# A change to a kernel

A Trainium2 kernel in Tile for eight cores. Each change is traced through the code before it is run; then its result is given, and at the end why.

## The inputs

From the reference program:

~~~python
kernel_name = 'mk_flamingo_gated_d1_seqx_r4_825e32'
~~~

The reference program's inputs, by name, type and shape, before any split over the cores:

~~~text
x: bfloat16 [4, 512, 512]
ctx_1024: bfloat16 [4, 512, 256]
g_xattn: bfloat16 [1]
g_ffn: bfloat16 [1]
L0_xattn_Wq: bfloat16 [128, 256]
L0_xattn_bq: bfloat16 [128]
L0_xattn_Wk: bfloat16 [128, 256]
L0_xattn_bk: bfloat16 [128]
L0_ffn_W_up: bfloat16 [2048, 512]
L0_ffn_W_gate: bfloat16 [2048, 512]
L0_ffn_W_down: bfloat16 [512, 2048]
~~~

## The kernel

This version passes the check below.

~~~python
import concourse.bass as bass
import concourse.tile as tile
from concourse import mybir
from concourse.libnrt import PhysicalAddress, get_dma_mask_from_physical, logical_to_physical_core_id
F32 = mybir.dt.float32
BF16 = mybir.dt.bfloat16
U16 = mybir.dt.uint16
ALU = mybir.AluOpType
ACT = mybir.ActivationFunctionType
AX = mybir.AxisListType
ET = mybir.EngineType
G8 = [list(range(8))]
NW = 2048 * 512
def input_shard_spec():
    b = ("core_a", "core_b")
    e = ("core_a", "core_b", "hbm")
    return {
        "x": (b, "hbm", None),
        "ctx_1024": (b, None, None),
        "L0_ffn_W_up": (e, None),
        "L0_ffn_W_gate": (e, None),
        "L0_ffn_W_down": (None, e),
    }
def kernel(tc, ins, outs):
    with (
        tc.sbuf_pool(name="sb", bufs=1) as sb,
        tc.psum_pool(name="ps", bufs=1) as pp,
        tc.manual_schedule(engines={ET.PE, ET.Activation, ET.DVE, ET.Pool, ET.SP}),
    ):
        _body(tc, ins, outs, sb, pp)
def _body(tc, ins, outs, sb, pp):
    nc = tc.nc
    V, S, PE = nc.vector, nc.scalar, nc.tensor
    out = outs[0][:, :, :].flatten_outer_dims()
    x_in = ins["x"][:, :, :].flatten_outer_dims()
    ctx_in = ins["ctx_1024"][:, :, :].flatten_outer_dims()
    def T(shape, dt, name):
        return sb.tile(shape, dt, name=name)
    def PB(k, shape, dt=F32):
        return pp.tile(shape, dt, name=f"bank{k}", tag=f"bank{k}")
    wraw = T([128, 3, 1024], BF16, "wraw")
    xs = T([128, 2, 512], BF16, "xs")
    cs = T([128, 4, 256], BF16, "cs")
    wqk = T([128, 2, 256], BF16, "wqk")
    bqk = T([128, 2], BF16, "bqk")
    gg = T([128, 2], BF16, "gg")
    nc.sync.dma_start(out=cs[:], in_=ctx_in.rearrange("(t p) c -> p t c", p=128))
    nc.sync.dma_start(out=wqk[:, 1], in_=ins["L0_xattn_Wk"][:, :])
    nc.sync.dma_start(out=wqk[:, 0], in_=ins["L0_xattn_Wq"][:, :])
    nc.sync.dma_start(out=wraw[:, 0].rearrange("p (j d) -> p j d", j=2), in_=ins["L0_ffn_W_up"][:, :].rearrange("(j p) d -> p j d", p=128))
    nc.sync.dma_start(out=bqk[:, 0:1], in_=ins["L0_xattn_bq"][:].unsqueeze(1))
    nc.sync.dma_start(out=bqk[:, 1:2], in_=ins["L0_xattn_bk"][:].unsqueeze(1))
    nc.sync.dma_start(out=xs[:], in_=x_in.rearrange("(t p) d -> p t d", p=128))
    nc.sync.dma_start(out=wraw[:, 1].rearrange("p (j d) -> p j d", j=2), in_=ins["L0_ffn_W_gate"][:, :].rearrange("(j p) d -> p j d", p=128))
    nc.sync.dma_start(out=gg[:, 0:1], in_=ins["g_xattn"][:].unsqueeze(0).to_broadcast([128, 1]))
    nc.sync.dma_start(out=gg[:, 1:2], in_=ins["g_ffn"][:].unsqueeze(0).to_broadcast([128, 1]))
    nc.sync.dma_start(out=wraw[:, 2].rearrange("p (t e) -> p t e", t=4), in_=ins["L0_ffn_W_down"][:, :].rearrange("(t p) e -> p t e", p=128))
    S.preload_act_table_set("natural_log_exp_and_others")
    stat_all = T([128, 8, 2], F32, "stat_all")
    stat_d = T([128, 8, 2], F32, "stat_d")
    w_all = [[T([128, 8, 4, 128], BF16, f"w_all{m}{j}") for j in range(2)] for m in range(2)]
    wd_all = [T([128, 8, 512], BF16, f"wd_all{j}") for j in range(2)]
    o_all = [T([128, 8, n], BF16, f"o_all{k}") for k, n in enumerate((256, 256, 256, 256))]
    zw = T([128, 128], BF16, "zw")
    nc.vector.memset(zw[:], 0.0)
    with tc.collective(
        replica_groups=G8,
        shared_outs=[stat_all[:], stat_d[:]] + [w_all[m][j][:] for m in range(2) for j in range(2)] + [t[:] for t in wd_all] + [t[:] for t in o_all],
        sems=12,
    ) as cc:
        def bcast(k, dst, src, pat="R p f -> S p R f"):
            n = cc.remote_dma_broadcast_einops(dst, src, remote_sem=cc.sems[k], repeat=pat)
            cc.wait_inc(cc.sems[k], n, acquire=[dst])
        ident = T([128, 128], BF16, "ident")
        V.memset(ident[:], 1.0)
        nc.gpsimd.affine_select(out=ident[:], in_=ident[:], compare_op=ALU.is_equal, fill=0.0, base=0, pattern=[[-1, 128]], channel_multiplier=1)
        identx = T([128, 130], BF16, "identx")
        nc.gpsimd.tensor_copy(identx[:, 0:128], ident[:])
        nc.gpsimd.memset(identx[:, 128:130], 1.0 / 512)
        onesb = T([128, 128], BF16, "onesb")
        V.memset(onesb[:], 1.0)
        invd = T([128, 128], BF16, "invd")
        V.memset(invd[:], 1.0 / 512)
        ones = T([128, 128], F32, "ones")
        V.memset(ones[:], 1.0)
        pst = T([128, 4], F32, "pst")
        V.memset(pst[:], 0.0)
        c192 = T([128, 1], F32, "c192")
        V.memset(c192[:], 192.0)
        eps = T([128, 1], F32, "eps")
        V.memset(eps[:], 1e-5)
        wmp = PB(1, [128, 128])
        def warm(n, o=wmp[:]):
            for _ in range(n):
                PE.matmul(o, zw[:], zw[:], start=True, stop=True)
        warm(23)
        cT = T([128, 2, 512], BF16, "cT")
        pc = [PB(3, [128, 512], BF16), PB(4, [128, 512], BF16)]
        for c in range(2):
            for t in range(4):
                PE.transpose(pc[c][:, t * 128:(t + 1) * 128], cs[:, t, c * 128:(c + 1) * 128], ident[:])
        wqkT = T([128, 2, 2, 128], BF16, "wqkT")
        pw = [PB(2, [128, 2, 128], BF16), PB(7, [128, 2, 128], BF16)]
        for m in (1, 0):
            for c in range(2):
                PE.transpose(pw[m][:, c], wqk[:, m, c * 128:(c + 1) * 128], ident[:])
        S.copy(cT[:, 0], pc[0][:])
        V.tensor_copy(cT[:, 1], pc[1][:])
        S.copy(wqkT[:, 1], pw[1][:])
        V.tensor_copy(wqkT[:, 0], pw[0][:])
        bqf = T([128, 2], F32, "bqf")
        V.tensor_copy(bqf[:], bqk[:])
        tg = T([128, 2], F32, "tg")
        warm(6)
        B = [5, 6, 3, 4]
        qkT = T([128, 2, 512], BF16, "qkT")
        pq = [[PB(B[2 - 2 * m + n], [128, 256]) for n in range(2)] for m in range(2)]
        for m in (1, 0):
            for n in range(2):
                for c in range(2):
                    PE.matmul(pq[m][n][:], wqkT[:, m, c], cT[:, c, n * 256:(n + 1) * 256], start=(c == 0), stop=(c == 1))
        wabs = T([128, 3, 1024], U16, "wabs")
        wTp = [None] * 3
        def w_abs(m):
            V.tensor_scalar(out=wabs[:, m], in0=wraw[:, m].bitcast(U16), scalar1=0x7FFF, scalar2=None, op0=ALU.bitwise_and)
        def w_transpose(m, bank):
            wTp[m] = PB(bank, [128, 1024], BF16)
            for j in range(2):
                for t in range(4):
                    if m < 2:
                        src = wraw[:, m].rearrange("p (j d) -> p j d", j=2)[:, j, t * 128:(t + 1) * 128]
                    else:
                        src = wraw[:, 2].rearrange("p (t e) -> p t e", t=4)[:, t, j * 128:(j + 1) * 128]
                    PE.transpose(wTp[m][:, (j * 4 + t) * 128:(j * 4 + t + 1) * 128], src, ident[:])
        def w_sum(m, o=None):
            o = misc[:, m:m + 1] if o is None else o
            for k in range(8):
                PE.matmul(o, wabs[:, m, k * 128:(k + 1) * 128].bitcast(BF16), onesb[:, 0:1], start=(k == 0), stop=(k == 7))
        pxt = PB(2, [128, 4, 256], BF16)
        for t in range(2):
            for j in range(4):
                PE.transpose(pxt[:, j, t * 128:(t + 1) * 128], xs[:, t, j * 128:(j + 1) * 128], ident[:])
        S.activation(out=wabs[:, 0].bitcast(BF16), in_=wraw[:, 0], func=ACT.Abs, accum_out=pst[:, 0:1])
        misc = PB(7, [128, 512])
        for m in (1, 0):
            S.activation(out=qkT[:, m, 0:256], in_=pq[m][0][:], func=ACT.Identity, bias=bqf[:, m:m + 1])
            V.tensor_scalar(out=qkT[:, m, 256:512], in0=pq[m][1][:], scalar1=bqf[:, m:m + 1], scalar2=None, op0=ALU.add)
            if m == 1:
                w_abs(1)
                w_sum(1)
        S.activation(out=tg[:], in_=gg[:], func=ACT.Exp, scale=2.0)
        xT = T([128, 4, 256], BF16, "xT")
        S.copy(xT[:], pxt[:])
        V.tensor_scalar(out=tg[:], in0=tg[:], scalar1=1.0, scalar2=None, op0=ALU.add)
        V.tensor_copy(pst[:, 1:2], misc[:, 1:2])
        bcast(0, stat_all[:], pst[:, 0:2])
        V.reciprocal(tg[:], tg[:])
        P = T([128, 4, 512], BF16, "P")
        PT = T([128, 4, 4, 128], BF16, "PT")
        nmx = T([128, 4], F32, "nmx")
        Z = T([128, 4], F32, "Z")
        dc = T([128, 4], F32, "dc")
        D = T([128, 4, 130], BF16, "D")
        pe = [None] * 4
        def energy(i):
            pe[i] = PB(B[i], [128, 512])
            PE.matmul(pe[i][:], qkT[:, 0, i * 128:(i + 1) * 128], qkT[:, 1], start=True, stop=True)
        def rowmax(i):
            V.tensor_reduce(out=nmx[:, i:i + 1], in_=pe[i][:], axis=AX.X, op=ALU.max, negate=True)
        def expo(i):
            S.activation(out=P[:, i], in_=pe[i][:], func=ACT.Exp, bias=nmx[:, i:i + 1], accum_out=Z[:, i:i + 1])
        def recip(i):
            V.reciprocal(dc[:, i:i + 1], Z[:, i:i + 1])
        def diag(i):
            V.tensor_scalar(out=D[:, i], in0=identx[:], scalar1=dc[:, i:i + 1], scalar2=tg[:, 0:1], op0=ALU.mult, op1=ALU.mult)
        def ptrans(i, pt):
            for j in range(4):
                PE.matmul(pt[:, j], P[:, i, j * 128:(j + 1) * 128], D[:, i, 0:128], start=True, stop=True)
            for j in range(4):
                PE.matmul(misc[:, 64 + j * 4 + i:65 + j * 4 + i], P[:, i, j * 128:(j + 1) * 128], D[:, i, 128:129], start=True, stop=True)
        def pevac(i, pt, eng):
            if eng is V:
                V.tensor_copy(PT[:, :, i], pt[:])
            else:
                S.copy(PT[:, :, i], pt[:])
        scl = T([128, 4], F32, "scl")
        inv = T([128, 4], F32, "inv")
        qa = [T([128, 512], BF16, f"qa{k}") for k in range(6)]
        qw = [T([128, 512], BF16, f"qw{k}") for k in range(6)]
        def q_round(m, j, eng):
            k = m * 2 + j
            src = wTp[m][:, j * 512:(j + 1) * 512]
            if eng is V:
                V.tensor_scalar(out=qa[k][:], in0=src, scalar1=inv[:, m:m + 1], scalar2=192.0, op0=ALU.mult, op1=ALU.add)
            else:
                S.activation(out=qa[k][:], in_=src, func=ACT.Identity, scale=inv[:, m:m + 1], bias=c192[:])
        def q_clip(m, j):
            k = m * 2 + j
            V.tensor_scalar(out=qa[k][:], in0=qa[k][:], scalar1=193.0, scalar2=191.0, op0=ALU.min, op1=ALU.max)
        def q_send(m, j):
            k = m * 2 + j
            V.tensor_scalar(out=qw[k][:], in0=qa[k][:], scalar1=192.0, scalar2=None, op0=ALU.subtract)
            dst = wd_all[j][:] if m == 2 else w_all[m][j][:].rearrange("p r t e -> p r (t e)")
            bcast(2 + k, dst, qw[k][:])
        def pt_bank(i):
            return PB(B[i], [128, 4, 128])
        mx = T([128, 2], F32, "mx")
        mxb = T([128, 2], BF16, "mxb")
        xx = T([128, 2, 128], F32, "xx")
        ssq = T([128, 2], F32, "ssq")
        var = T([128, 2], F32, "var")
        lv = T([128, 2], F32, "lv")
        sd = T([128, 2], F32, "sd")
        R1 = T([128, 2], F32, "R1")
        e2 = T([128, 2], F32, "e2")
        ml = T([128, 2], F32, "ml")
        Ds = T([128, 2, 128], BF16, "Ds")
        De = T([128, 2, 128], BF16, "De")
        for i in range(4):
            energy(i)
        w_transpose(0, 0)
        w_transpose(1, 1)
        rowmax(0)
        V.tensor_scalar(out=tg[:], in0=tg[:], scalar1=-2.0, scalar2=1.0, op0=ALU.mult, op1=ALU.add)
        PE.matmul(misc[:, 8:24], ones[:], stat_all[:].rearrange("p r f -> p (r f)"), start=True, stop=True)
        rowmax(1)
        rowmax(2)
        for i in range(3):
            expo(i)
        recip(0)
        V.tensor_reduce(out=scl[:, 0:2], in_=misc[:, 8:24].rearrange("p (r f) -> p f r", r=8), axis=AX.X, op=ALU.add)
        rowmax(3)
        V.tensor_scalar(out=scl[:, 0:2], in0=scl[:, 0:2], scalar1=1.0 / NW, scalar2=1e-8, op0=ALU.mult, op1=ALU.add)
        diag(0)
        V.reciprocal(inv[:, 0:2], scl[:, 0:2])
        recip(1)
        expo(3)
        gram = PB(2, [128, 2, 128])
        for t in range(2):
            for j in range(4):
                c = xT[:, j, t * 128:(t + 1) * 128]
                PE.matmul(gram[:, t], c, c, start=(j == 0), stop=(j == 3))
        for t in range(2):
            for j in range(4):
                PE.matmul(misc[:, 128 + t:129 + t], xT[:, j, t * 128:(t + 1) * 128], invd[:, 0:1], start=(j == 0), stop=(j == 3))
        pts = [pt_bank(0)]
        ptrans(0, pts[0])
        pevac(0, pts[0], S)
        q_round(0, 0, V)
        diag(1)
        pts.append(pt_bank(1))
        ptrans(1, pts[1])
        pevac(1, pts[1], S)
        q_clip(0, 0)
        recip(2)
        V.tensor_copy(mx[:], misc[:, 128:130])
        q_send(0, 0)
        diag(2)
        pts.append(pt_bank(2))
        ptrans(2, pts[2])
        recip(3)
        V.tensor_tensor_reduce(out=xx[:, 0], in0=gram[:, 0], in1=ident[:], scale=1.0, scalar=0.0, op0=ALU.mult, op1=ALU.add, accum_out=ssq[:, 0:1])
        diag(3)
        V.tensor_tensor_reduce(out=xx[:, 1], in0=gram[:, 1], in1=ident[:], scale=1.0, scalar=0.0, op0=ALU.mult, op1=ALU.add, accum_out=ssq[:, 1:2])
        V.tensor_tensor(out=var[:], in0=mx[:], in1=mx[:], op=ALU.mult)
        V.tensor_copy(mxb[:], mx[:])
        V.scalar_tensor_tensor(out=var[:], in0=ssq[:], scalar=1.0 / 512, in1=var[:], op0=ALU.mult, op1=ALU.subtract)
        pevac(2, pts[2], V)
        S.activation(out=lv[:], in_=var[:], func=ACT.Ln, bias=eps[:])
        S.activation(out=sd[:], in_=lv[:], func=ACT.Exp, scale=0.5)
        x2T = [None] * 4
        def xmix(i):
            x2T[i] = PB(B[i], [128, 256])
            for j in range(4):
                PE.matmul(x2T[i][:], PT[:, j, i], xT[:, j], start=(j == 0), stop=False)
        def xadd(i):
            for t in range(2):
                PE.matmul(x2T[i][:, t * 128:(t + 1) * 128], xs[:, t, i * 128:(i + 1) * 128], Ds[:, t], start=False, stop=(t == 1))
        xmix(0)
        pts.append(pt_bank(3))
        ptrans(3, pts[3])
        pevac(3, pts[3], S)
        xmix(1)
        for t in range(2):
            V.tensor_scalar(out=Ds[:, t], in0=ident[:], scalar1=sd[:, t:t + 1], scalar2=None, op0=ALU.mult)
        abb = T([128, 4], BF16, "abb")
        with nc.allow_low_precision("bf16 like the probabilities themselves"):
            V.tensor_reduce(out=abb[:], in_=misc[:, 64:80].rearrange("p (j i) -> p j i", i=4), axis=AX.X, op=ALU.add)
        V.tensor_scalar(out=e2[:], in0=var[:], scalar1=1e-5, scalar2=1e-5, op0=ALU.add, op1=ALU.mult)
        q_round(1, 0, V)
        pM = misc[:, 256:512]
        for j in range(4):
            PE.matmul(pM, abb[:, j:j + 1].to_broadcast([128, 128]), xT[:, j], start=(j == 0), stop=False)
        for t in range(2):
            PE.matmul(pM[:, t * 128:(t + 1) * 128], mxb[:, t:t + 1].to_broadcast([128, 128]), Ds[:, t], start=False, stop=(t == 1))
        xmix(2)
        S.activation(out=wabs[:, 2].bitcast(BF16), in_=wraw[:, 2], func=ACT.Abs, accum_out=pst[:, 2:3])
        mean = T([128, 256], F32, "mean")
        S.copy(mean[:], pM)
        for i in range(3):
            xadd(i)
        xmix(3)
        xadd(3)
        q_clip(1, 0)
        for t in range(2):
            V.tensor_scalar(out=De[:, t], in0=ident[:], scalar1=e2[:, t:t + 1], scalar2=None, op0=ALU.mult)
        q_send(1, 0)
        bcast(1, stat_d[:], pst[:, 2:4])
        hT = T([128, 4, 256], BF16, "hT")
        sq = T([128, 4, 256], BF16, "sq")
        for i in range(4):
            V.tensor_tensor(out=hT[:, i], in0=x2T[i][:], in1=mean[:], op=ALU.subtract)
            S.activation(out=sq[:, i], in_=hT[:, i], func=ACT.Square)
        S.activation(out=R1[:], in_=lv[:], func=ACT.Exp, scale=-0.5)
        ml2 = T([128, 2], F32, "ml2")
        q_round(0, 1, V)
        q_clip(0, 1)
        q_round(1, 1, V)
        q_send(0, 1)
        q_clip(1, 1)
        for t in range(2):
            V.tensor_tensor_reduce(out=xx[:, t], in0=mean[:, t * 128:(t + 1) * 128], in1=ident[:], scale=1.0, scalar=0.0, op0=ALU.mult, op1=ALU.add, accum_out=ml2[:, t:t + 1])
        q_send(1, 1)
        V.tensor_scalar(out=ml[:], in0=mx[:], scalar1=tg[:, 0:1], scalar2=None, op0=ALU.mult)
        V.tensor_tensor(out=ml[:], in0=ml2[:], in1=ml[:], op=ALU.subtract)
        def proj(m, j, r2, bank):
            b = PB(bank, [128, 2, 256])
            for u in range(2):
                for t in range(4):
                    PE.matmul(b[:, u], w_all[m][j][:, r2 * 2 + u, t], hT[:, t], start=(t == 0), stop=(t == 3))
            return b
        ups = [PB(2, [128, 2, 256]), PB(B[0], [128, 2, 256])]
        for u in range(2):
            for t in range(4):
                for r2 in range(2):
                    PE.matmul(ups[r2][:, u], w_all[0][0][:, r2 * 2 + u, t], hT[:, t], start=(t == 0), stop=(t == 3))
        pv = PB(7, [128, 512])
        for j in range(4):
            PE.matmul(pv[:, 0:256], invd[:], sq[:, j], start=(j == 0), stop=False)
        for t in range(2):
            PE.matmul(pv[:, t * 128:(t + 1) * 128], onesb[:], De[:, t], start=False, stop=(t == 1))
        R = T([128, 256], F32, "R")
        Rl = T([128, 2], F32, "Rl")
        S.activation(out=R[:], in_=pv[:, 0:256], func=ACT.Ln)
        S.activation(out=R[:], in_=R[:], func=ACT.Exp, scale=-0.5)
        S.preload_act_table_set("silu_and_others")
        V.tensor_tensor(out=ml[:], in0=ml[:], in1=R1[:], op=ALU.mult)
        hid = T([128, 2, 8, 256], BF16, "hid")
        def flat(a):
            return a.rearrange("p a b -> p (a b)")
        def upscale(pu):
            su = sb.tile([128, 2, 256], F32, name="su", tag="su", bufs=3)
            V.tensor_tensor(out=su[:], in0=pu[:], in1=R[:].unsqueeze(1).to_broadcast([128, 2, 256]), op=ALU.mult)
            sl = sb.tile([128, 512], F32, name="sl", tag="sl", bufs=4)
            S.activation(out=sl[:], in_=flat(su[:]), func=ACT.Silu, scale=scl[:, 0:1])
            return sl
        def gated(j, r2, sl, pg):
            V.tensor_tensor(out=flat(hid[:, j, r2 * 2:r2 * 2 + 2]), in0=sl[:], in1=flat(pg[:]), op=ALU.mult)
        ups.append(proj(0, 0, 2, B[1]))
        ups.append(proj(0, 0, 3, B[2]))
        w_transpose(2, 0)
        sls = [upscale(u) for u in ups[:3]]
        gs = [proj(1, 0, 0, B[3])]
        PE.matmul(pv[:, 272:288], ones[:], stat_d[:].rearrange("p r f -> p (r f)"), start=True, stop=True)
        gated(0, 0, sls[0], gs[0])
        V.tensor_reduce(out=scl[:, 2:3], in_=pv[:, 272:288].rearrange("p (r f) -> p f r", r=8)[:, 0:1], axis=AX.X, op=ALU.add)
        for t in range(2):
            V.tensor_tensor_reduce(out=xx[:, t], in0=R[:, t * 128:(t + 1) * 128], in1=ident[:], scale=1.0, scalar=0.0, op0=ALU.mult, op1=ALU.add, accum_out=Rl[:, t:t + 1])
        V.tensor_scalar(out=scl[:, 2:3], in0=scl[:, 2:3], scalar1=1.0 / NW, scalar2=1e-8, op0=ALU.mult, op1=ALU.add)
        sls.append(upscale(ups[3]))
        V.reciprocal(inv[:, 2:3], scl[:, 2:3])
        gs.append(proj(1, 0, 1, 1))
        gated(0, 1, sls[1], gs[1])
        q_round(2, 0, V)
        gs.append(proj(1, 0, 2, 2))
        q_clip(2, 0)
        gated(0, 2, sls[2], gs[2])
        q_send(2, 0)
        gs.append(proj(1, 0, 3, B[0]))
        pu = [proj(0, 1, 0, B[1])]
        q_round(2, 1, V)
        gated(0, 3, sls[3], gs[3])
        q_clip(2, 1)
        sl = [upscale(pu[0])]
        q_send(2, 1)
        cf = T([128, 2], F32, "cf")
        V.tensor_scalar(out=cf[:], in0=Rl[:], scalar1=scl[:, 1:2], scalar2=scl[:, 2:3], op0=ALU.mult, op1=ALU.mult)
        V.tensor_scalar(out=cf[:], in0=cf[:], scalar1=tg[:, 1:2], scalar2=None, op0=ALU.mult)
        x2 = T([128, 2, 512], F32, "x2")
        pg = [proj(1, 1, 0, B[2])]
        ph = PB(7, [128, 2, 512], BF16)
        for t in range(2):
            for i in range(4):
                PE.transpose(ph[:, t, i * 128:(i + 1) * 128], hT[:, i, t * 128:(t + 1) * 128], ident[:])
        for t in range(2):
            S.activation(out=x2[:, t], in_=ph[:, t], func=ACT.Identity, scale=R1[:, t:t + 1], bias=ml[:, t:t + 1])
        order = [B[3], 1, 2, B[0], 0, B[1]]
        for r2 in range(1, 4):
            pu.append(proj(0, 1, r2, order[2 * r2 - 2]))
            sl.append(upscale(pu[r2]))
            gated(1, r2 - 1, sl[r2 - 1], pg[r2 - 1])
            pg.append(proj(1, 1, r2, order[2 * r2 - 1]))
        gated(1, 3, sl[3], pg[3])
        om = T([128, 2, 512], BF16, "om")
        pieces = [(0, 0, 256), (0, 256, 512), (1, 0, 256), (1, 256, 512)]
        for k, (t, lo, hi) in enumerate(pieces):
            po = PB([B[2], B[3], 1, 2][k], [128, hi - lo])
            for j in range(2):
                for r in range(8):
                    PE.matmul(po[:], hid[:, j, r, t * 128:(t + 1) * 128], wd_all[j][:, r, lo:hi], start=(j == 0 and r == 0), stop=(j == 1 and r == 7))
            V.scalar_tensor_tensor(out=om[:, t, lo:hi], in0=po[:], scalar=cf[:, t:t + 1], in1=x2[:, t, lo:hi], op0=ALU.mult, op1=ALU.add)
        outv = out.rearrange("(r t p) d -> t p r d", r=8, t=2)
        for arm in tc.SwitchCoreId([ET.Pool, ET.SP], n=256):
            rank = arm.logical % 8
            phys = [logical_to_physical_core_id(arm.logical - rank + r, arm.node_id_4, trn_type="TRN2") for r in range(8)]
            dst = PhysicalAddress.from_phys(phys[0])
            mask = [get_dma_mask_from_physical(p, phys[0]) for p in phys]
            total = sum(bin(m).count("1") for m in mask[1:])
            for k, (t, lo, hi) in enumerate(pieces):
                if rank:
                    cc.remote_dma(
                        o_all[k][:, rank],
                        om[:, t, lo:hi],
                        remote_sem=cc.sems[8 + k],
                        pid=dst.pnc,
                        routing_id=dst.rid,
                        dma_engine_mask=mask[rank],
                    )
                else:
                    nc.sync.dma_start(out=outv[t][:, 0, lo:hi], in_=om[:, t, lo:hi])
                    cc.wait_inc(cc.sems[8 + k], total, acquire=[o_all[k][:]])
                    nc.sync.dma_start(out=outv[t][:, 1:8, lo:hi], in_=o_all[k][:, 1:8])
~~~

## The check

Each version is built for the chip and then run in the instruction-level simulator with its race detector on. The run must end, and the outputs must be finite and agree with the reference within bounds. A version can fail by a data race, a semaphore race, a deadlock, NaN or inf, wrong values, a read of memory that it has not written, or a refusal by the build. The simulator fills memory that was never written with NaN and refuses most reads of bytes that still belong to an earlier tile. Tile gives a tile its slot at its first write; tiles of one tag take their slots in the order in which the code first writes them, while other ready work may be reordered; a deadlock over slots is found when the kernel is built. The race detector takes semaphore waits and drains, with what follows from them, as order. Queue order serves between TensorE's matmuls and transposes, except in the row-tile case below; on another engine it does not order a compute instruction's write after an earlier compute instruction's read, whatever the distance. It also counts as data races, when nothing orders them, two engines on one PSUM bank and 32-partition quadrant, reads included; two matmuls from different row tiles of one tiling mode into one bank and quadrant; and two Pool instructions in which different Q7 cores both read or both write the same 16 partitions, the cores being counted from each operand's start partition. A wait on an engine's compute instruction covers its earlier compute instructions. Most reads of SBUF or PSUM bytes last written under another tensor's name are refused, padding included.

## Change 1, to the kernel above

~~~diff
--- before.py
+++ after.py
@@ -44,7 +44,8 @@
     wqk = T([128, 2, 256], BF16, "wqk")
     bqk = T([128, 2], BF16, "bqk")
     gg = T([128, 2], BF16, "gg")
-    nc.sync.dma_start(out=cs[:], in_=ctx_in.rearrange("(t p) c -> p t c", p=128))
+    for k in range(2):
+        nc.sync.dma_start(out=cs[:, 2 * k:2 * k + 2], in_=ctx_in[k * 256:(k + 1) * 256].rearrange("(t p) c -> p t c", p=128))
     nc.sync.dma_start(out=wqk[:, 1], in_=ins["L0_xattn_Wk"][:, :])
     nc.sync.dma_start(out=wqk[:, 0], in_=ins["L0_xattn_Wq"][:, :])
     nc.sync.dma_start(out=wraw[:, 0].rearrange("p (j d) -> p j d", j=2), in_=ins["L0_ffn_W_up"][:, :].rearrange("(j p) d -> p j d", p=128))
@@ -93,11 +94,11 @@
         def warm(n, o=wmp[:]):
             for _ in range(n):
                 PE.matmul(o, zw[:], zw[:], start=True, stop=True)
-        warm(23)
+        warm(19)
         cT = T([128, 2, 512], BF16, "cT")
         pc = [PB(3, [128, 512], BF16), PB(4, [128, 512], BF16)]
-        for c in range(2):
-            for t in range(4):
+        for t in range(4):
+            for c in range(2):
                 PE.transpose(pc[c][:, t * 128:(t + 1) * 128], cs[:, t, c * 128:(c + 1) * 128], ident[:])
         wqkT = T([128, 2, 2, 128], BF16, "wqkT")
         pw = [PB(2, [128, 2, 128], BF16), PB(7, [128, 2, 128], BF16)]
@@ -147,13 +148,10 @@
             V.tensor_scalar(out=qkT[:, m, 256:512], in0=pq[m][1][:], scalar1=bqf[:, m:m + 1], scalar2=None, op0=ALU.add)
             if m == 1:
                 w_abs(1)
-                w_sum(1)
         S.activation(out=tg[:], in_=gg[:], func=ACT.Exp, scale=2.0)
         xT = T([128, 4, 256], BF16, "xT")
         S.copy(xT[:], pxt[:])
         V.tensor_scalar(out=tg[:], in0=tg[:], scalar1=1.0, scalar2=None, op0=ALU.add)
-        V.tensor_copy(pst[:, 1:2], misc[:, 1:2])
-        bcast(0, stat_all[:], pst[:, 0:2])
         V.reciprocal(tg[:], tg[:])
         P = T([128, 4, 512], BF16, "P")
         PT = T([128, 4, 4, 128], BF16, "PT")
@@ -216,25 +214,20 @@
         ml = T([128, 2], F32, "ml")
         Ds = T([128, 2, 128], BF16, "Ds")
         De = T([128, 2, 128], BF16, "De")
-        for i in range(4):
+        energy(0)
+        w_sum(1)
+        for i in range(1, 4):
             energy(i)
         w_transpose(0, 0)
         w_transpose(1, 1)
         rowmax(0)
+        V.tensor_copy(pst[:, 1:2], misc[:, 1:2])
+        bcast(0, stat_all[:], pst[:, 0:2])
         V.tensor_scalar(out=tg[:], in0=tg[:], scalar1=-2.0, scalar2=1.0, op0=ALU.mult, op1=ALU.add)
-        PE.matmul(misc[:, 8:24], ones[:], stat_all[:].rearrange("p r f -> p (r f)"), start=True, stop=True)
-        rowmax(1)
-        rowmax(2)
-        for i in range(3):
+        for i in range(1, 4):
+            rowmax(i)
+        for i in range(4):
             expo(i)
-        recip(0)
-        V.tensor_reduce(out=scl[:, 0:2], in_=misc[:, 8:24].rearrange("p (r f) -> p f r", r=8), axis=AX.X, op=ALU.add)
-        rowmax(3)
-        V.tensor_scalar(out=scl[:, 0:2], in0=scl[:, 0:2], scalar1=1.0 / NW, scalar2=1e-8, op0=ALU.mult, op1=ALU.add)
-        diag(0)
-        V.reciprocal(inv[:, 0:2], scl[:, 0:2])
-        recip(1)
-        expo(3)
         gram = PB(2, [128, 2, 128])
         for t in range(2):
             for j in range(4):
@@ -243,31 +236,38 @@
         for t in range(2):
             for j in range(4):
                 PE.matmul(misc[:, 128 + t:129 + t], xT[:, j, t * 128:(t + 1) * 128], invd[:, 0:1], start=(j == 0), stop=(j == 3))
+        PE.matmul(misc[:, 8:24], ones[:], stat_all[:].rearrange("p r f -> p (r f)"), start=True, stop=True)
         pts = [pt_bank(0)]
+        warm(8, pts[0][:, 0])
+        recip(0)
+        V.tensor_copy(mx[:], misc[:, 128:130])
+        recip(1)
+        diag(0)
+        V.tensor_reduce(out=scl[:, 0:2], in_=misc[:, 8:24].rearrange("p (r f) -> p f r", r=8), axis=AX.X, op=ALU.add)
+        diag(1)
         ptrans(0, pts[0])
         pevac(0, pts[0], S)
-        q_round(0, 0, V)
-        diag(1)
         pts.append(pt_bank(1))
         ptrans(1, pts[1])
         pevac(1, pts[1], S)
-        q_clip(0, 0)
         recip(2)
-        V.tensor_copy(mx[:], misc[:, 128:130])
-        q_send(0, 0)
+        V.tensor_scalar(out=scl[:, 0:2], in0=scl[:, 0:2], scalar1=1.0 / NW, scalar2=1e-8, op0=ALU.mult, op1=ALU.add)
         diag(2)
+        V.reciprocal(inv[:, 0:2], scl[:, 0:2])
+        recip(3)
         pts.append(pt_bank(2))
+        warm(3, pts[2][:, 0])
         ptrans(2, pts[2])
-        recip(3)
-        V.tensor_tensor_reduce(out=xx[:, 0], in0=gram[:, 0], in1=ident[:], scale=1.0, scalar=0.0, op0=ALU.mult, op1=ALU.add, accum_out=ssq[:, 0:1])
+        pevac(2, pts[2], S)
         diag(3)
-        V.tensor_tensor_reduce(out=xx[:, 1], in0=gram[:, 1], in1=ident[:], scale=1.0, scalar=0.0, op0=ALU.mult, op1=ALU.add, accum_out=ssq[:, 1:2])
+        q_round(0, 0, V)
         V.tensor_tensor(out=var[:], in0=mx[:], in1=mx[:], op=ALU.mult)
         V.tensor_copy(mxb[:], mx[:])
+        q_clip(0, 0)
+        V.tensor_tensor_reduce(out=xx[:, 0], in0=gram[:, 0], in1=ident[:], scale=1.0, scalar=0.0, op0=ALU.mult, op1=ALU.add, accum_out=ssq[:, 0:1])
+        q_send(0, 0)
+        V.tensor_tensor_reduce(out=xx[:, 1], in0=gram[:, 1], in1=ident[:], scale=1.0, scalar=0.0, op0=ALU.mult, op1=ALU.add, accum_out=ssq[:, 1:2])
         V.scalar_tensor_tensor(out=var[:], in0=ssq[:], scalar=1.0 / 512, in1=var[:], op0=ALU.mult, op1=ALU.subtract)
-        pevac(2, pts[2], V)
-        S.activation(out=lv[:], in_=var[:], func=ACT.Ln, bias=eps[:])
-        S.activation(out=sd[:], in_=lv[:], func=ACT.Exp, scale=0.5)
         x2T = [None] * 4
         def xmix(i):
             x2T[i] = PB(B[i], [128, 256])
@@ -280,23 +280,23 @@
         pts.append(pt_bank(3))
         ptrans(3, pts[3])
         pevac(3, pts[3], S)
+        S.activation(out=lv[:], in_=var[:], func=ACT.Ln, bias=eps[:])
+        S.activation(out=sd[:], in_=lv[:], func=ACT.Exp, scale=0.5)
         xmix(1)
-        for t in range(2):
-            V.tensor_scalar(out=Ds[:, t], in0=ident[:], scalar1=sd[:, t:t + 1], scalar2=None, op0=ALU.mult)
+        xmix(2)
         abb = T([128, 4], BF16, "abb")
         with nc.allow_low_precision("bf16 like the probabilities themselves"):
             V.tensor_reduce(out=abb[:], in_=misc[:, 64:80].rearrange("p (j i) -> p j i", i=4), axis=AX.X, op=ALU.add)
         V.tensor_scalar(out=e2[:], in0=var[:], scalar1=1e-5, scalar2=1e-5, op0=ALU.add, op1=ALU.mult)
         q_round(1, 0, V)
+        for t in range(2):
+            V.tensor_scalar(out=Ds[:, t], in0=ident[:], scalar1=sd[:, t:t + 1], scalar2=None, op0=ALU.mult)
         pM = misc[:, 256:512]
         for j in range(4):
             PE.matmul(pM, abb[:, j:j + 1].to_broadcast([128, 128]), xT[:, j], start=(j == 0), stop=False)
         for t in range(2):
             PE.matmul(pM[:, t * 128:(t + 1) * 128], mxb[:, t:t + 1].to_broadcast([128, 128]), Ds[:, t], start=False, stop=(t == 1))
-        xmix(2)
         S.activation(out=wabs[:, 2].bitcast(BF16), in_=wraw[:, 2], func=ACT.Abs, accum_out=pst[:, 2:3])
-        mean = T([128, 256], F32, "mean")
-        S.copy(mean[:], pM)
         for i in range(3):
             xadd(i)
         xmix(3)
@@ -309,7 +309,7 @@
         hT = T([128, 4, 256], BF16, "hT")
         sq = T([128, 4, 256], BF16, "sq")
         for i in range(4):
-            V.tensor_tensor(out=hT[:, i], in0=x2T[i][:], in1=mean[:], op=ALU.subtract)
+            V.tensor_tensor(out=hT[:, i], in0=x2T[i][:], in1=pM, op=ALU.subtract)
             S.activation(out=sq[:, i], in_=hT[:, i], func=ACT.Square)
         S.activation(out=R1[:], in_=lv[:], func=ACT.Exp, scale=-0.5)
         ml2 = T([128, 2], F32, "ml2")
@@ -319,7 +319,7 @@
         q_send(0, 1)
         q_clip(1, 1)
         for t in range(2):
-            V.tensor_tensor_reduce(out=xx[:, t], in0=mean[:, t * 128:(t + 1) * 128], in1=ident[:], scale=1.0, scalar=0.0, op0=ALU.mult, op1=ALU.add, accum_out=ml2[:, t:t + 1])
+            V.tensor_tensor_reduce(out=xx[:, t], in0=pM[:, t * 128:(t + 1) * 128], in1=ident[:], scale=1.0, scalar=0.0, op0=ALU.mult, op1=ALU.add, accum_out=ml2[:, t:t + 1])
         q_send(1, 1)
         V.tensor_scalar(out=ml[:], in0=mx[:], scalar1=tg[:, 0:1], scalar2=None, op0=ALU.mult)
         V.tensor_tensor(out=ml[:], in0=ml2[:], in1=ml[:], op=ALU.subtract)
~~~

### Trace

1. The diff, in order.
- Load of `cs`: one DMA becomes two, `cs[:, 2k:2k+2]` from `ctx_in[k*256:(k+1)*256]`.
- `warm(23)` becomes `warm(19)`, and the transposes into `pc[c]` (banks 3, 4) run with t outermost.
- `w_sum(1)`, the copy into `pst[:, 1:2]` and `bcast(0, ...)` move later, past `energy(0)` and `rowmax(0)`.
- The matmul into `misc[:, 8:24]` (bank 7) moves behind gram and the mean columns. The `scl`/`inv` chain, diags, recips, `mx` and q work are reordered.
- `warm(8, pts[0][:, 0])` and `warm(3, pts[2][:, 0])` write banks 5 and 3. `pevac(2)` goes to ScalarE.
- `lv`, `sd`, `Ds` and `xmix(2)` move.
- `mean` and `S.copy(mean[:], pM)` go. `hT` and `ml2` read `pM = misc[:, 256:512]` directly.

2. `cs`. For k=0, rows 0..255 fill t=0,1. For k=1, rows 256..511 fill t=2,3. With p=128 each half has shape [128, 2, 256], equal to its destination. All four t slices are written before the transposes read them, and the t order matches the old `(t p)` split.

3. `pc` transposes. Now t=0 writes `pc[0][:, 0:128]`, then `pc[1][:, 0:128]`; the last trip writes columns 384:512 of both. Could one transpose clear what another needs? The Trainium skill's PSUM page says a 2-byte transpose clears the bank's written-bits but overwrites and never accumulates. All data stays, and runs of 128 bf16 are even and aligned. The eight outputs are unchanged.

4. `w_sum(1)` and `misc`. `w_sum(1)` makes the first write to `misc`, in tag bank7 after `pw[1]`. `S.copy(wqkT[:, 1], pw[1][:])` is that tile's reader, and it precedes the q/k matmuls. `wabs[:, 1]` is written by `w_abs(1)` in the earlier m loop. `pst[:, 1:2]` is copied from `misc[:, 1:2]` after that group, and only then is `pst[:, 0:2]` sent. Column 0 comes from the `wabs[:, 0]` activation, printed earlier. The names and bytes match.

5. Could moving the broadcast close a cycle between cores? The send needs `w_sum(1)`, `rowmax(0)` on the V queue, and the copy. `rowmax(0)` needs `energy(0)`. None of these needs `stat_all`. Its reader, the matmul into `misc[:, 8:24]`, now stands behind gram and the mean columns on PE, which need `xT` from `S.copy(xT[:], pxt[:])`, also free of `stat_all`. Every core can send before it waits.

6. Accumulation in bank 7. The order on PE is: the `misc[:, 1:2]` group, the `misc[:, 128+t]` groups, the 8:24 matmul, then the ptrans columns 64..79. Each group has its stop before another start in that bank. `pM` starts at j=0 over columns 256:512, adds j=1..3, then the two Ds pieces. No other matmul into `misc` lies between. The `start` of the 8:24 matmul clears bits, not the data of 128:130, so `V.tensor_copy(mx[:], misc[:, 128:130])` keeps its values.

7. The new warm writes. `pts[0]` is bank B[0]=5, and its preceding tile is `pe[0]`, read by `rowmax(0)` and `expo(0)`. Both are issued earlier in V and S order and do not need `pts[0]`. `warm(8)` writes zeros to `pt[:, 0]`, and `ptrans(0)` overwrites that with `start=True`. For `pts[2]`, bank 3, the same holds after `rowmax(2)` and `expo(2)`. `pts[3]`, bank 4, needs `expo(3)`, now in `range(4)`. No slot waits on a later instruction.

8. The V and S reorder. `inv[:, 0:2]` is written before `q_round(0, 0, V)`. `dc` 0..3 each precede their diag. `tg` receives its final form before `diag(0)`. `ssq`, then `var`, precede `lv` and `e2`. S does `pevac(3)`, then `lv`, then `sd`. V reaches `Ds` after `q_round(1, 0, V)`, which needs only `wTp[1]` and `inv`. `pevac(3)` needs `ptrans(3)` and `diag(3)`, which stand before `Ds`. PE's `xmix(2)` in bank 3 waits for `pevac(2, pts[2], S)`, which precedes `lv` on S. Nothing circles.

9. Removal of `mean`. All its uses are replaced: `hT`, and `ml2`, which now takes `pM` and SBUF `ident`. The bank 7 tile lives until the `ml2` reductions. `pv = PB(7, ...)` is first written after them in dependency, and those reductions do not need `pv`. Release is possible.

10. The operands of `V.tensor_tensor(out=hT[:, i], in0=x2T[i][:], in1=pM, op=ALU.subtract)`. `x2T[i]` is `PB(B[i], [128, 256])`, a PSUM tile. `pM` is `misc[:, 256:512]`, also PSUM. Formerly `in1=mean[:]` was SBUF. Is a pair of PSUM inputs legal? The Trainium skill's PSUM page states that a VectorE instruction may take at most one tensor input from PSUM, and that given two the second is read as zeros with no error on the chip. Neither exception applies: `pM` is a [128, 256] tensor, not a pointer scalar, and this is no match-value pair. All four trips i=0..3 break the rule.

11. Compare the neighbours. `upscale` has PSUM `pu` with SBUF `R`; `gated` has SBUF `sl` with PSUM `pg`; gram's reduction has PSUM gram with SBUF `ident`. The new `ml2` also has only one. So only the `hT` subtraction is illegal. If it ran with zeros, `hT` would be the uncentred x2, `sq` would give a mean square in place of a variance, and every output would be off. Both ways this fails; the difference is whether the build catches the operand pair, and the printed lines do not show that check.

12. Weighing. The reorders, slots and broadcast close. The certain fault is the pair of PSUM inputs in the `hT` subtraction, which lies in the static form of the instruction and is visible when it is built. A refusal would be met before any value is computed; uncentred values are the second outcome. The forecast is a refusal by the build, with wrong values next.

Verdict before the run: the build refuses it (chance of passing: 14 in 100).

### Result

The version was refused by the build.

~~~text
AssertionError: tensor_tensor: in0 and in1 cannot both be in PSUM; an instruction reads at most one non-scalar input from PSUM (copy one to SBUF first)
~~~

## Why change 1 failed

Another version passed the same check. Against the failing version:

~~~diff
--- before.py
+++ after.py
@@ -297,6 +297,8 @@
         for t in range(2):
             PE.matmul(pM[:, t * 128:(t + 1) * 128], mxb[:, t:t + 1].to_broadcast([128, 128]), Ds[:, t], start=False, stop=(t == 1))
         S.activation(out=wabs[:, 2].bitcast(BF16), in_=wraw[:, 2], func=ACT.Abs, accum_out=pst[:, 2:3])
+        mean = T([128, 256], F32, "mean")
+        S.copy(mean[:], pM)
         for i in range(3):
             xadd(i)
         xmix(3)
@@ -309,7 +311,7 @@
         hT = T([128, 4, 256], BF16, "hT")
         sq = T([128, 4, 256], BF16, "sq")
         for i in range(4):
-            V.tensor_tensor(out=hT[:, i], in0=x2T[i][:], in1=pM, op=ALU.subtract)
+            V.tensor_tensor(out=hT[:, i], in0=x2T[i][:], in1=mean[:], op=ALU.subtract)
             S.activation(out=sq[:, i], in_=hT[:, i], func=ACT.Square)
         S.activation(out=R1[:], in_=lv[:], func=ACT.Exp, scale=-0.5)
         ml2 = T([128, 2], F32, "ml2")
@@ -319,7 +321,7 @@
         q_send(0, 1)
         q_clip(1, 1)
         for t in range(2):
-            V.tensor_tensor_reduce(out=xx[:, t], in0=pM[:, t * 128:(t + 1) * 128], in1=ident[:], scale=1.0, scalar=0.0, op0=ALU.mult, op1=ALU.add, accum_out=ml2[:, t:t + 1])
+            V.tensor_tensor_reduce(out=xx[:, t], in0=mean[:, t * 128:(t + 1) * 128], in1=ident[:], scale=1.0, scalar=0.0, op0=ALU.mult, op1=ALU.add, accum_out=ml2[:, t:t + 1])
         q_send(1, 1)
         V.tensor_scalar(out=ml[:], in0=mx[:], scalar1=tg[:, 0:1], scalar2=None, op0=ALU.mult)
         V.tensor_tensor(out=ml[:], in0=ml2[:], in1=ml[:], op=ALU.subtract)
~~~

The rule comes from the message, and the PSUM page of the Trainium skill agrees: a VectorE instruction takes at most one tensor input from PSUM.

The failing version writes `V.tensor_tensor(out=hT[:, i], in0=x2T[i][:], in1=pM, op=ALU.subtract)`. The first input is `x2T[i] = PB(B[i], [128, 256])`, a PSUM tile. The second is `pM = misc[:, 256:512]`, a [128, 256] slice of `misc`, which is `PB(7, [128, 512])`, also PSUM. It is a full tensor, not a pointer scalar. The assertion names `tensor_tensor`, `in0` and `in1`. The message does not say which trip raised it; all four trips break the rule alike. No other printed `tensor_tensor` takes two PSUM inputs.

The change brought this about by deleting `mean = T([128, 256], F32, "mean")` and `S.copy(mean[:], pM)`, which moved the second input into SBUF through ScalarE. The repair restores those two lines and puts `in1=mean[:]` back into the subtraction. It also puts `mean` back into the `ml2` reduction, which was legal with `pM` as its one PSUM input. That cures the fault: the second input is again an SBUF tile written by the copy before it is read.

On a chip. The build refuses this version, so no program exists and nothing reaches a chip.

The trace in hindsight. Step 10 decided it: it placed both inputs of the `hT` subtraction in PSUM and ruled out the pointer-scalar exception. Recounted: bank 7 for `misc`, columns 64 to 79 for the ptrans sums, banks 5, 3 and 4 for `pts[0]`, `pts[2]` and `pts[3]`, and four offending trips all stand.

Step 11 left open whether the build checks the operand pair; the assertion settles that it does. The zero-read outcome named there is not run. The passing version keeps the split load, the moved broadcast, the warm writes and the reordering, so its pass supports the closings of steps 2 to 8 in the simulator. Step 9 concerned the removal of `mean`, which the passing version undoes, so its account of bank 7 is not run.

To carry over. When a change deletes an SBUF copy of a PSUM result and lets VectorE read PSUM directly, check the memory of the other tensor input of each rewritten instruction. Only one of them may be in PSUM.
